# A change to a kernel

A Trainium2 kernel in raw Bass for eight cores. Each change is traced through the code before it is run; then its result is given, and at the end why.

## The inputs

The reference program's inputs, by name, type and shape, before any split over the cores:

~~~text
L0_attn_hidden_states: float32 [2, 512, 512]
L0_attn_w_qa: float32 [512, 192]
L0_attn_g_qa: float32 [192]
L0_attn_w_qb: float32 [192, 6144]
L0_attn_w_kva: float32 [512, 128]
L0_attn_g_kva: float32 [64]
L0_attn_w_kvb: float32 [64, 8192]
L0_attn_w_o: float32 [4096, 512]
L0_ffn_lora_A: float32 [8, 16, 512]
L0_ffn_lora_B: float32 [8, 512, 16]
L0_ffn_W: float32 [512, 512]
L0_ffn_bias: float32 [512]
L0_ffn_lora_weights: float32 [8]
L0_c: float32 [2, 512]
L0_wmod: float32 [512, 3072]
~~~

## The kernel

This version passes the check below. Parts that the changes do not touch are left out, as marked.

~~~python
from contextlib import ExitStack
import numpy as np
import concourse.bass as bass
from concourse import mybir
CORES = 8
B, S, H = 2, 512, 512
NH = 32
QR, KVR, RD, ND, VD = 192, 64, 64, 128, 128
P = 128
KT = S // P
HC = H // P
QRB = QR - P
LAT = QR + KVR + RD
WQ_COLS = QR + KVR
GH = 4
G = NH // GH
SECTIONS = 6
SCALING = (ND + RD) ** -0.5
EPS_LN, EPS_RMS = 1e-5, 1e-6
SHIFT_A, SCALE_A, GATE_A, SHIFT_B, SCALE_B, GATE_B = range(SECTIONS)
WARM_UP = 16
KEEP_WARM = 3
KEEP_WARM_EARLY = 4
KEEP_WARM_LATE = 5
PIECES = (slice(0, H // 2), slice(H // 2, 3 * H // 4), slice(3 * H // 4, H))
T_LAG = 3
WO_LAG = 7
O_LAG = 10
PROBS = 6
RAW_WQ = 3
WO_RING = 6
W_RING = 4
EARLY_ABSORB = 4
ABSORBED_IN = {3: 4, 5: 5, 11: 6, 15: 7}
GATE_A_AT, GATE_B_AT = 6, 19
GATE_STEPS = (7, 10, 14), (20, 22, 27)
SUM_AT = {GATE_A: 0, SHIFT_B: 1, GATE_B: 2, SCALE_B: 0}
SUMMED_IN = {GATE_A: (-2, -1, 0, 0), SHIFT_B: (10, 11, 11, 12), GATE_B: (15, 15, 18, 18), SCALE_B: (23, 26, 30, 31)}
def build(nc, x, c_col, w_lat, g_lat_q, g_lat_k, wq_pack, rope_pack, wv_pack, wo_pack, w_mod,
          lora_a, lora_b, lora_w, w_ffn, bias, ident_in, rope_q, rope_k, out):
    fp32 = mybir.dt.float32
    f32r = mybir.dt.float32r
    ALU = mybir.AluOpType
    ACT = mybir.ActivationFunctionType
    AX_X = mybir.AxisListType.X
    ctx = ExitStack()
    with ctx:
        def sb(name, shape, dt=fp32, where=ctx):
            return where.enter_context(nc.sbuf_tensor(name, shape, dt))
        def sem(name):
            return ctx.enter_context(nc.semaphore(name))
        ident = sb("ident", [P, P])
        x_own = sb("x_own", [P, H])
        ropeq = sb("ropeq", [P, 2, RD])
        ropek = sb("ropek", [P, 2, KT, RD])
        gq = sb("gq", [P, 2])
        gk = sb("gk", [P, KVR])
        bias_b = sb("bias_b", [P, H])
        c_in = sb("c_in", [P, HC])
        e_col = sb("e_col", [P, HC])
        s_col = sb("s_col", [P, HC])
        ones = sb("ones", [P, P])
        mod_col = sb("mod_col", [P, 4, HC])
        stats = sb("stats", [P, KT, 6])
        mv = sb("mv", [P, KT, 2])
        sd = sb("sd", [P, KT])
        rs = sb("rs", [P, KT])
        shift = sb("shift", [P, KT])
        table = sb("table", [P, 1])
        eps_ln = sb("eps_ln", [P, 1])
        wm = sb("wm", [P, HC, H])
        mod_sum = sb("mod_sum", [P, 3, H])
        gates = sb("gates", [P, 2, H])
        kt_hi = sb("kt_hi", [P, S], f32r)
        kt_lo = sb("kt_lo", [P, S], f32r)
        kc = sb("kc", [P, KT, P], f32r)
        qa_hi = sb("qa_hi", [P, P], f32r)
        qa_lo = sb("qa_lo", [P, P], f32r)
        qb_hi = sb("qb_hi", [P, P], f32r)
        qb_lo = sb("qb_lo", [P, P], f32r)
        wq_in = sb("wq_in", [P, RAW_WQ, GH, WQ_COLS])
        rope_in = sb("rope_in", [P, RAW_WQ, 2, GH, RD])
        wh = sb("wh", [P, W_RING, 2, GH, P], f32r)
        wl = sb("wl", [P, W_RING, GH, P], f32r)
        first = ExitStack()
        x_rest = sb("x_rest", [P, KT - 1, H], where=first)
        xn = sb("xn", [P, KT, H], where=first)
        h_t = sb("h_t", [P, HC, S], where=first)
        w_l = sb("w_l", [P, HC, LAT], where=first)
        kp = sb("kp", [P, KT, P], where=first)
        k_raw = sb("k_raw", [P, KT, RD], where=first)
        k_rot = sb("k_rot", [P, KT, RD], where=first)
        sq_k = sb("sq_k", [P, KT, KVR], where=first)
        first.close()
        pt_hi = sb("pt_hi", [P, 2, KT, GH, P], f32r)
        pt_lo = sb("pt_lo", [P, 2, KT, GH, P], f32r)
        q_tok = sb("q_tok", [P, 2 * P])
        ssq = sb("ssq", [P, 1 + KT])
        nrm = sb("nrm", [P, 1 + KT])
        rms = sb("rms", [P, 1 + KT])
        qs = sb("qs", [P, GH, P])
        q_cos = sb("q_cos", [P, GH, RD])
        q_sin = sb("q_sin", [P, GH, RD])
        q_hi = sb("q_hi", [P, 2, GH * P], f32r)
        q_lo = sb("q_lo", [P, 2, GH * P], f32r)
        neg_max = sb("neg_max", [P, PROBS])
        row_sum = sb("row_sum", [P, PROBS])
        row_rec = sb("row_rec", [P, PROBS])
        x_sb = sb("x_sb", [P, GH * P])
        wv_in = sb("wv_in", [P, 2, GH, VD])
        v_hi = sb("v_hi", [P, 2, GH * P], f32r)
        v_lo = sb("v_lo", [P, 2, GH * P], f32r)
        wo_in = sb("wo_in", [P, 2, GH, H])
        early_mod = ExitStack()
        wm_a = sb("wm_a", [P, 2, HC, H], where=early_mod)
        early_mod.close()
        wo_hi = sb("wo_hi", [P, WO_RING, H], f32r)
        wo_lo = sb("wo_lo", [P, WO_RING, H], f32r)
        lora_a_sb = sb("lora_a_sb", [P, HC, P])
        lora_b_sb = sb("lora_b_sb", [P, H])
        lora_w_sb = sb("lora_w_sb", [P, 1])
        w_ffn_sb = sb("w_ffn_sb", [P, HC, H])
        lora_h = sb("lora_h", [P, P])
        late = ExitStack()
        x2 = sb("x2", [P, H], where=late)
        xn2 = sb("xn2", [P, H], where=late)
        h2 = sb("h2", [P, HC, P], where=late)
        y = sb("y", [P, H], where=late)
        late.close()
        probs = sb("probs", [P, PROBS, S])
        ps = [ctx.enter_context(nc.psum_tensor(f"ps{i}", [P, S], fp32)) for i in range(8)]
        s_bank, t_bank, pv_bank, q_bank, v_bank, o_bank = ps[0:2], ps[2:4], ps[4], ps[5], ps[6], ps[7]
        turn_bank, q_lat_bank, mod_bank = ps[0:4], ps[4], ps[5]
        kv_bank, kt_bank = (ps[6], ps[2]), ps[0:2]
        ld_c, ld_ident, ld_lat_q, ld_lat_k, ld_rope, ld_gain, ld_bias, ld_lora, ld_ffn, stored = (
            sem(n) for n in ("ld_c", "ld_ident", "ld_lat_q", "ld_lat_k", "ld_rope", "ld_gain", "ld_bias", "ld_lora", "ld_ffn",
                             "stored"))
        ld_x = [sem(f"ld_x{t}") for t in range(KT)]
        ld_mod = [[sem(f"ld_mod{s}_{k}") for k in range(HC)] for s in range(SECTIONS)]
        ld_wq, ld_rw, ld_wvo = ([sem(f"{n}{g}") for g in range(G)] for n in ("ld_wq", "ld_rw", "ld_wvo"))
        dve_step, pool_step = sem("dve_step"), sem("pool_step")
        ones_ready, e_ready, silu_ready, shift_ready, var_ready, sd_ready, xn_act, xn_dve, turned, mod_done, mod_ready = (
            sem(n) for n in ("ones_ready", "e_ready", "silu_ready", "shift_ready", "var_ready", "sd_ready", "xn_act", "xn_dve",
                             "turned", "mod_done", "mod_ready"))
        own_modulated, rest_act, rest_dve = (sem(n) for n in ("own_modulated", "rest_act", "rest_dve"))
        q_lat_done, kv_done, q_squared, k_squared, q_nrm, k_nrm, q_tok_ready, kp_ready, kc_ready = (
            sem(n) for n in ("q_lat_done", "kv_done", "q_squared", "k_squared", "q_nrm", "k_nrm",
                             "q_tok_ready", "kp_ready", "kc_ready"))
        scale_act, scale_added = sem("scale_act"), sem("scale_added")
        scale_summed, k_rope_copied, k_roped = (sem(n) for n in ("scale_summed", "k_rope_copied", "k_roped"))
        q_lat_turned, k_turned, qlat_hi, qlat_lo, kt_hi_ready, kt_lo_ready = (
            sem(n) for n in ("q_lat_turned", "k_turned", "qlat_hi", "qlat_lo", "kt_hi_ready", "kt_lo_ready"))
        absorbed, w_hi_ready, w_lo_ready, rope_hi_ready, rope_lo_ready = (
            sem(n) for n in ("absorbed", "w_hi_ready", "w_lo_ready", "rope_hi_ready", "rope_lo_ready"))
        q_done, q_copied, q_roped, qt_done, q_hi_ready, q_lo_ready = (
            sem(n) for n in ("q_done", "q_copied", "q_roped", "qt_done", "q_hi_ready", "q_lo_ready"))
        s_done, max_ready, exp_done, rec_ready, normed, normed_dve, t_done, t_hi_ready, t_lo_ready = (
            sem(n) for n in ("s_done", "max_ready", "exp_done", "rec_ready", "normed", "normed_dve", "t_done", "t_hi_ready",
                             "t_lo_ready"))
        pv_done, x_ready, v_done, v_hi_ready, v_lo_ready, wo_hi_ready, wo_lo_ready, o_done = (
            sem(n) for n in ("pv_done", "x_ready", "v_done", "v_hi_ready", "v_lo_ready", "wo_hi_ready", "wo_lo_ready",
                             "o_done"))
        chunk_summed = sem("chunk_summed")
        mod2_ready = sem("mod2_ready")
        o_half, w_ffn_gated = sem("o_half"), sem("w_ffn_gated")
        wo_lo_dve, gate_size = sem("wo_lo_dve"), sem("gate_size")
# ... lines 167 to 174 left out
        def slots():
            return range(NH)
        def tokens(t):
            return x_own[:, :] if t == 0 else x_rest[:, t - 1, :]
        def group_in(g):
            return g if 0 <= g < G else None
        def absorb_bank(g):
            return (o_bank, t_bank[1], o_bank, v_bank)[g] if g < EARLY_ABSORB else v_bank
        def key_half(k):
            tiles = slice(2 * k, 2 * k + 2)
            return tiles, slice(2 * k * P, 2 * (k + 1) * P), kv_bank[k][:, 0:2 * P].rearrange("p (t d) -> p t d", d=P)
        def copied_before(i):
            return 2 if GATE_B_AT < i else 0
        def on_vector(i):
            return i >= WO_LAG and i % GH == GH - 1
        def split_on_vector(m):
            return m in (NH - 5, NH - 3, NH - 1)
        def wo_split_by(m):
            before = sum(split_on_vector(n) for n in range(m + 1))
            return (wo_lo_dve, before) if split_on_vector(m) else (wo_lo_ready, m + 1 - before)
        def ffn_bank(k):
            return (t_bank[1], pv_bank, v_bank)[k][:, 0:PIECES[k].stop - PIECES[k].start]
        def queries_by(g):
            return g + 2 if g >= 0 else 0
        def query_part(g, half):
            heads = slice(2 * half, 2 * half + 2) if g == 0 else slice(0, GH)
            return (half + 1 if g == 0 else queries_by(g), heads, slice(heads.start * P, heads.stop * P),
                    q_lat_bank if g == 0 and half else q_bank)
        def values_of(g):
            return v_hi[:, g % 2, :], v_lo[:, g % 2, :]
        def normed_by(i):
            before = sum(on_vector(n) for n in range(i + 1))
            return (normed_dve, before) if on_vector(i) else (normed, i + 1 - before)
        def wait_count(eng, semaphore, count):
            if count > 0:
                eng.wait_ge(semaphore, count)
        @block.sync
        def _(sp):
            def load_wq(g):
                if g >= RAW_WQ:
                    sp.wait_ge(absorbed, g - RAW_WQ + 1)
                    sp.wait_ge(rope_lo_ready, 2 * (g - RAW_WQ + 1))
                sp.dma_start(wq_in[:, g % RAW_WQ], wq_pack[g]).then_inc(ld_wq[g], 16)
                sp.dma_start(rope_in[:, g % RAW_WQ], rope_pack[g]).then_inc(ld_rw[g], 16)
            def load_wo(g):
                if g >= 2:
                    sp.wait_ge(v_done, g - 1)
                    sp.wait_ge(wo_lo_ready, GH * (g - 1))
                sp.dma_start(wv_in[:, g % 2], wv_pack[g]).then_inc(ld_wvo[g], 16)
                sp.dma_start(wo_in[:, g % 2], wo_pack[g]).then_inc(ld_wvo[g], 16)
            def load_mod(section, sections_before):
                wait_count(sp, mod_summed, sections_before)
                for k in range(HC):
                    sp.dma_start(wm[:, k, :], w_mod[section, :, k, :]).then_inc(ld_mod[section][k], 16)
# ... lines 229 to 241 left out
            sp.dma_start(ropek[:, :, :, :], rope_k).then_inc(ld_rope, 16)
            sp.dma_start(ropeq[:, :, :], rope_q).then_inc(ld_rope, 16)
            load_mod(GATE_A, 0)
            for g in range(1, RAW_WQ):
                load_wq(g)
            load_wq(3)
            load_wo(0)
            load_wq(4)
            load_wo(1)
            for g in range(5, G):
                load_wq(g)
            for g in range(2, G):
                if g <= 4:
                    load_mod((SHIFT_B, GATE_B, SCALE_B)[g - 2], g + 1)
                load_wo(g)
                if g == 5:
                    sp.dma_start(bias_b[:, :], bias.partition_broadcast(P)).then_inc(ld_bias, 16)
                    sp.dma_start(lora_a_sb[:, :, :], lora_a).then_inc(ld_lora, 16)
                    sp.dma_start(lora_b_sb[:, :], lora_b).then_inc(ld_lora, 16)
                    sp.dma_start(lora_w_sb[:, :], lora_w).then_inc(ld_lora, 16)
                    sp.dma_start(w_ffn_sb[:, :, :], w_ffn).then_inc(ld_ffn, 16)
            for k, cols in enumerate(PIECES):
                sp.wait_ge(y_ready, k + 1)
                sp.dma_start(out[:, cols], y[:, cols]).then_inc(stored, 16)
            sp.wait_ge(stored, 16 * len(PIECES))
        @block.tensor
        def _(pe):
            mm = nc.tensor.matmul
            turn = nc.tensor.transpose
            def mod_columns(bank, col, place):
                for n in range(HC):
                    last = mm(bank[:, col + n:col + n + 1], mod_sum[:, place, n * P:(n + 1) * P], ones[:, 0:1],
                              start=True, stop=True)
                return last
            def mod_rows(bank, place):
                return mm(bank[:, :], ones[:, :], mod_sum[:, place, :], start=True, stop=True)
            def absorb(g):
                pe.wait_ge(ld_wq[g], 16)
                bank = absorb_bank(g)
                for h in range(GH):
                    mm(bank[:, h * P:h * P + KVR], wq_in[:, g % RAW_WQ, h, 0:P], wq_in[:, g % RAW_WQ, h, QR:WQ_COLS],
                       start=True, stop=True)
                for h in range(GH):
                    last = mm(bank[0:QRB, h * P + KVR:(h + 1) * P], wq_in[:, g % RAW_WQ, h, P:QR],
                              wq_in[:, g % RAW_WQ, h, QR:WQ_COLS], start=True, stop=True)
                last.then_inc(absorbed, 1)
            def query(g, half=0):
                _, heads, cols, bank = query_part(g, half)
                pe.wait_ge(w_hi_ready, 2 * (g + 1))
                pe.wait_ge(w_lo_ready, 2 * (g + 1))
                pe.wait_ge(rope_hi_ready, g + 1)
                pe.wait_ge(rope_lo_ready, 2 * (g + 1))
                if g == 0:
                    pe.wait_ge(qlat_hi, 2)
                    pe.wait_ge(qlat_lo, 2)
                else:
                    pe.wait_ge(q_lo_ready, queries_by(g - 1))
                hi_a = wh[:, g % W_RING, 0, heads].rearrange("p h d -> p (h d)")
                lo_a = wl[:, g % W_RING, heads].rearrange("p h d -> p (h d)")
                hi_lo_b = wh[:, g % W_RING, 1, heads].rearrange("p h d -> p (h d)")
                mm(bank[:, cols], qa_lo[:, :], hi_a, start=True, stop=False)
                mm(bank[:, cols], qa_hi[:, :], lo_a, start=False, stop=False)
                mm(bank[:, cols], qb_lo[:, :], hi_lo_b, start=False, stop=False)
                mm(bank[:, cols], qb_hi[:, :], hi_lo_b, start=False, stop=False)
                mm(bank[:, cols], qa_hi[:, :], hi_a, start=False, stop=True).then_inc(q_done, 1)
            def turn_query(g, half=0):
                count, heads, _, bank = query_part(g, half)
                pe.wait_ge(q_roped, count)
                for h in range(heads.start, heads.stop):
                    last = turn(bank[:, h * P:(h + 1) * P], qs[:, h, :], ident[:, :])
                last.then_inc(qt_done, 1)
            def keep_warm(count, bank=o_bank):
                for _ in range(count):
                    mm(bank[:, 0:P], ones[:, :], ones[:, :], start=True, stop=True)
            def key_latents(t):
                for c in range(HC):
                    last = mm(kv_bank[t // 2][:, t % 2 * P:(t % 2 + 1) * P], h_t[:, c, t * P:(t + 1) * P], w_l[:, c, QR:LAT],
                              start=(c == 0), stop=(c == HC - 1))
                if t % 2:
                    last.then_inc(kv_done, 1)
            def turn_keys(k):
                pe.wait_ge(kp_ready, k + 1)
                pe.wait_ge(k_roped, k + 1)
                for t in range(2):
                    last = turn(kt_bank[k][:, t * P:(t + 1) * P], kp[:, 2 * k + t, :], ident[:, :])
                last.then_inc(k_turned, 1)
            pe.wait_ge(ones_ready, 1)
            keep_warm(WARM_UP)
            pe.wait_ge(ld_ident, 16)
            def turn_tokens(t):
                pe.wait_ge(xn_act if t < 2 else xn_dve, t + 1 if t < 2 else t - 1)
                for c in range(HC):
                    last = turn(turn_bank[c][:, t * P:(t + 1) * P], xn[:, t, c * P:(c + 1) * P], ident[:, :])
                last.then_inc(turned, 1)
            turn_tokens(0)
            keep_warm(KEEP_WARM_EARLY)
            pe.wait_ge(scale_act, HC)
            pe.wait_ge(scale_added, 1)
            for n in range(HC // 2):
                cols = slice(n * P, (n + 1) * P)
                for k, part in enumerate((mod_sum[:, 0, cols], wm_a[:, 0, 2, cols], wm_a[:, 0, 3, cols])):
                    mm(mod_bank[:, n:n + 1], part, ones[:, 0:1], start=(k == 0), stop=(k == HC - 2))
            pe.wait_ge(scale_summed, 2)
            for n in range(HC // 2, HC):
                mm(mod_bank[:, n:n + 1], mod_sum[:, 0, n * P:(n + 1) * P], ones[:, 0:1], start=True, stop=True)
            keep_warm(KEEP_WARM)
            pe.wait_ge(mod_summed, 2)
            mod_columns(mod_bank, HC, 1).then_inc(mod_done, 1)
            keep_warm(KEEP_WARM)
            pe.wait_ge(ld_lat_q, 16)
            for c in range(HC):
                pe.wait_ge(own_modulated, c + 1)
                last = mm(q_lat_bank[:, 0:QR], h_t[:, c, 0:P], w_l[:, c, 0:QR], start=(c == 0), stop=(c == HC - 1))
            last.then_inc(q_lat_done, 1)
            pe.wait_ge(ld_lat_k, 16)
            key_latents(0)
            for t in range(1, KT):
                turn_tokens(t)
            absorb(0)
            pe.wait_ge(q_tok_ready, 1)
            for j in range(2):
                last = turn(q_bank[:, j * P:(j + 1) * P], q_tok[:, j * P:(j + 1) * P], ident[:, :])
            last.then_inc(q_lat_turned, 1)
            pe.wait_ge(rest_act, 2)
            pe.wait_ge(rest_dve, 2)
            for t in range(1, KT):
                key_latents(t)
            query(0, 0)
            query(0, 1)
            turn_keys(0)
            absorb(1)
            turn_query(0, 0)
            turn_keys(1)
            turn_query(0, 1)
            def scores(i):
                g, h = divmod(i, GH)
                new_queries = h == 0 or (g == 0 and h == 2)
                count = query_part(g, h // 2)[0]
                if new_queries:
                    pe.wait_ge(q_hi_ready, count)
                if i == 0:
                    pe.wait_ge(kt_lo_ready, 1)
# ... lines 384 to 387 left out
                if new_queries:
                    pe.wait_ge(q_lo_ready, count)
                mm(bank[:, :], q_lo[:, g % 2, cols], kt_hi[:, :], start=False, stop=False)
                if i == 0:
                    pe.wait_ge(kt_lo_ready, 2)
                mm(bank[:, :], q_hi[:, g % 2, cols], kt_lo[:, :], start=False, stop=True).then_inc(s_done, 1)
            def turn_probs(i):
                pe.wait_ge(*normed_by(i))
                if i == 1:
                    pe.wait_ge(w_lo_ready, 2 * 2)
                wait_count(pe, t_lo_ready, i - 1)
                for j in range(KT):
                    last = turn(t_bank[i % 2][:, j * P:(j + 1) * P], probs[:, i % PROBS, j * P:(j + 1) * P], ident[:, :])
                last.then_inc(t_done, 1)
            def weigh_latents(g, part):
                if part is pt_hi:
                    pe.wait_ge(t_hi_ready, GH * (g + 1))
                    if g == 0:
                        pe.wait_ge(kc_ready, 2)
                    wait_count(pe, x_ready, g)
                else:
                    pe.wait_ge(t_lo_ready, GH * (g + 1))
                for j in range(KT):
                    last = mm(pv_bank[:, :], kc[:, j, :], part[:, g % 2, j].rearrange("p h q -> p (h q)"),
                              start=(part is pt_hi and j == 0), stop=(part is pt_lo and j == KT - 1))
                last.then_inc(pv_half if part is pt_hi else pv_done, 1)
            def values(g):
                pe.wait_ge(ld_wvo[g], 32)
                pe.wait_ge(x_ready, g + 1)
                wait_count(pe, v_lo_ready, g)
                wait_count(pe, w_lo_ready, 2 * min(G, EARLY_ABSORB + g + 2))
                wait_count(pe, extra_copied, copied_before(GH * (g + 2) + 1))
                for h in range(GH):
                    cols = slice(h * P, (h + 1) * P)
                    last = mm(v_bank[:, cols], wv_in[:, g % 2, h, :], x_sb[:, cols], start=True, stop=True)
                last.then_inc(v_done, 1)
# ... lines 424 to 436 left out
            def project_last_group():
# ... lines 438 to 440 left out
                for k in range(2):
                    pe.wait_ge(exp_done, NH)
                    half = slice(k * H // 2, (k + 1) * H // 2)
                    for h in range(GH):
                        m = NH - GH + h
                        pe.wait_ge(*wo_split_by(m))
                        cols, r = slice(h * P, (h + 1) * P), m % WO_RING
                        bank = s_bank[k][:, 0:H // 2]
                        mm(bank, lo[:, cols], wo_hi[:, r, half], start=(h == 0), stop=False)
                        mm(bank, hi[:, cols], wo_lo[:, r, half], start=False, stop=False)
                        last = mm(bank, hi[:, cols], wo_hi[:, r, half], start=False, stop=(h == GH - 1))
                    last.then_inc(o_half, 1)
            for i in slots():
# ... lines 454 to 527 left out
        def _(dve):
            v = nc.vector
            chain = [0]
            def link(ins):
                chain[0] += 1
                ins.then_inc(dve_step, 1)
                dve.wait_ge(dve_step, chain[0])
            dve.wait_ge(ones_ready, 2)
            dve.wait_ge(e_ready, 1)
            link(v.tensor_scalar(e_col[:, :], e_col[:, :], 1.0, None, ALU.add))
            link(v.reciprocal(e_col[:, :], e_col[:, :]))
            v.tensor_tensor(s_col[:, :], c_in[:, :], e_col[:, :], ALU.mult).then_inc(silu_ready, 1)
            def sum_chunk(place, rows, k, cols=slice(0, H)):
                total = mod_sum[:, place, cols]
                if k == 0:
                    return v.tensor_scalar(total, rows, s_col[:, 0:1], None, ALU.mult)
                return v.scalar_tensor_tensor(total, rows, s_col[:, k:k + 1], total, ALU.mult, ALU.add)
            def norm_tokens(n):
                tiles = (range(1), range(1, KT))[n]
                for t in tiles:
                    dve.wait_ge(ld_x[t], 16)
                    last = v.bn_stats(stats[:, t, :], tokens(t))
                link(last)
                for t in tiles:
                    last = v.bn_aggr(mv[:, t, :], stats[:, t, :])
                last.then_inc(var_ready, 1)
            def norm_scales(n):
                part = (slice(0, 1), slice(1, KT))[n]
                dve.wait_ge(var_ready, n + 1)
                dve.wait_ge(sd_ready, n + 1)
                link(v.reciprocal(rs[:, part], sd[:, part]))
                v.scalar_tensor_tensor(shift[:, part], mv[:, part, 0], -1.0, rs[:, part], ALU.mult,
                                       ALU.mult).then_inc(shift_ready, 1)
            norm_tokens(0)
            norm_scales(0)
            dve.wait_ge(silu_ready, 1)
            for section, place, first_col, done in ((SCALE_A, 0, H // 2, scale_summed), (SHIFT_A, 1, 0, mod_summed)):
                width = (H - first_col) // 2
                for k in range(HC):
                    dve.wait_ge(ld_mod[section][k], 16)
                    for n in range(2):
                        cols = slice(first_col + n * width, first_col + (n + 1) * width)
                        if k > 0:
                            dve.wait_ge(dve_step, chain[0] - 1)
                        last = sum_chunk(place, wm_a[:, place, k, cols], k, cols)
                        if k < HC - 1:
                            last.then_inc(dve_step, 1)
                            chain[0] += 1
                        else:
                            last.then_inc(done, 1)
                            dve.wait_ge(dve_step, chain[0])
            norm_tokens(1)
            norm_scales(1)
            dve.wait_ge(shift_ready, 2)
            for t in range(2, KT):
                v.tensor_scalar(xn[:, t, :], tokens(t), mv[:, t, 0:1], rs[:, t:t + 1],
                                ALU.subtract, ALU.mult).then_inc(xn_dve, 1)
            def absorbed_low(g):
                dve.wait_ge(w_hi_ready, 2 * (g + 1))
                bank = absorb_bank(g)
                parts = bank[:, :].rearrange("p (h a d) -> p a h d", a=2, d=KVR)
                v.tensor_tensor(wl[:, g % W_RING, :, 0:KVR], parts[:, 0], wh[:, g % W_RING, 0, :, 0:KVR].bitcast(fp32),
                                ALU.subtract).then_inc(w_lo_ready, 1)
                v.tensor_tensor(wh[QRB:P, g % W_RING, 1, :, 0:KVR], parts[0:QRB, 1],
                                wh[0:QRB, g % W_RING, 1, :, 0:KVR].bitcast(fp32), ALU.subtract).then_inc(w_lo_ready, 1)
            def rope_query(g, which=0):
                count, heads, _, _ = query_part(g, which)
                dve.wait_ge(q_copied, count)
                def by_head(table):
                    return table.unsqueeze(1).broadcast_to((P, heads.stop - heads.start, table.shape[1]))
                half = RD // 2
                v.tensor_tensor(q_cos[:, heads, :], qs[:, heads, KVR:P], by_head(ropeq[:, 0, :]), ALU.mult)
                v.tensor_tensor(q_sin[:, heads, 0:half], qs[:, heads, KVR + half:P], by_head(ropeq[:, 1, 0:half]),
                                ALU.mult)
                link(v.tensor_tensor(q_sin[:, heads, half:RD], qs[:, heads, KVR:KVR + half],
                                     by_head(ropeq[:, 1, half:RD]), ALU.mult))
                v.tensor_tensor(qs[:, heads, KVR:P], q_cos[:, heads, :], q_sin[:, heads, :], ALU.add).then_inc(q_roped, 1)
            def query_low(g, half=0):
                count, _, cols, bank = query_part(g, half)
                dve.wait_ge(q_hi_ready, count)
                v.tensor_tensor(q_lo[:, g % 2, cols], bank[:, cols], q_hi[:, g % 2, cols].bitcast(fp32),
                                ALU.subtract).then_inc(q_lo_ready, 1)
            def sum_sections(i):
                for n, (section, summed_in) in enumerate(SUMMED_IN.items()):
                    for k in range(HC):
                        if summed_in[k] != i:
                            continue
                        dve.wait_ge(ld_mod[section][k], 16)
                        if k == 0 and section == SCALE_B:
                            dve.wait_ge(gate_ready, 1)
                        if k > 0:
                            dve.wait_ge(chunk_summed, (HC - 1) * n + k)
                        sum_chunk(SUM_AT[section], wm[:, k, :], k).then_inc(chunk_summed if k < HC - 1 else mod_summed, 1)
            dve.wait_ge(q_nrm, 1)
            link(v.tensor_scalar(nrm[:, 0:1], nrm[:, 0:1], QR ** -0.5 / SCALING, EPS_RMS / SCALING, ALU.mult, ALU.add))
            link(v.reciprocal(rms[:, 0:1], nrm[:, 0:1]))
            v.tensor_scalar(q_tok[:, 0:QR], q_lat_bank[:, 0:QR], rms[:, 0:1], None, ALU.mult)
            v.tensor_scalar(q_tok[:, QR:2 * P], q_lat_bank[:, P:QR], rms[:, 0:1], None,
                            ALU.mult).then_inc(q_tok_ready, 1)
            dve.wait_ge(turned, KT)
            dve.wait_ge(mod_ready, 2)
            for c in range(2):
                v.tensor_scalar(h_t[:, c, P:S], turn_bank[c][:, P:S], mod_col[:, 0, c:c + 1],
                                mod_col[:, 1, c:c + 1], ALU.mult, ALU.add).then_inc(rest_dve, 1)
            dve.wait_ge(mod_done, 1)
            sum_sections(-2)
            absorbed_low(0)
            for j, (hi, lo) in enumerate(((qa_hi, qa_lo), (qb_hi, qb_lo))):
                dve.wait_ge(qlat_hi, 2)
                v.scalar_tensor_tensor(lo[:, :], q_bank[:, j * P:(j + 1) * P], gq[:, j:j + 1], hi[:, :].bitcast(fp32),
                                       ALU.mult, ALU.subtract).then_inc(qlat_lo, 1)
            def norm_keys(k):
                tiles, _, lat = key_half(k)
                sums = slice(1 + 2 * k, 3 + 2 * k)
                dve.wait_ge(k_nrm, k + 1)
                link(v.tensor_scalar(nrm[:, sums], nrm[:, sums], KVR ** -0.5, EPS_RMS, ALU.mult, ALU.add))
                link(v.reciprocal(rms[:, sums], nrm[:, sums]))
                for t in range(2):
                    last = v.scalar_tensor_tensor(kp[:, 2 * k + t, 0:KVR], lat[:, t, 0:KVR],
                                                  rms[:, 1 + 2 * k + t:2 + 2 * k + t], gk[:, :], ALU.mult, ALU.mult)
                last.then_inc(kp_ready, 1)
            def keys_low(k):
                _, keys, _ = key_half(k)
                dve.wait_ge(kt_hi_ready, k + 1)
                v.tensor_tensor(kt_lo[:, keys], kt_bank[k][:, 0:2 * P], kt_hi[:, keys].bitcast(fp32),
                                ALU.subtract).then_inc(kt_lo_ready, 1)
            dve.wait_ge(ld_rope, 32)
            norm_keys(0)
            sum_sections(-1)
            norm_keys(1)
            rope_query(0, 0)
            keys_low(0)
            rope_query(0, 1)
            query_low(0, 0)
            keys_low(1)
            query_low(0, 1)
            def finish_gate(kind, step):
                gate, size = gates[:, kind, :], mod_sum[:, SUM_AT[(GATE_A, GATE_B)[kind]], :]
                if step == 0:
                    dve.wait_ge(gate_abs, kind + 1)
                    v.tensor_scalar(gate, (o_bank, v_bank)[kind][:, :], 0.0, 2.0, ALU.is_ge,
                                    ALU.mult).then_inc(extra_copied, 1)
                elif step == 1:
                    v.tensor_scalar(size, size, 0.25, None, ALU.max).then_inc(gate_size, 1)
                else:
                    dve.wait_ge(extra_copied, kind + 1)
                    dve.wait_ge(gate_size, kind + 1)
                    v.scalar_tensor_tensor(gate, gate, -1.0, size, ALU.add, ALU.mult).then_inc(gate_ready, 1)
            def finish_gates(i, steps):
                for kind in range(2):
                    for step in steps:
                        if GATE_STEPS[kind][step] == i:
                            finish_gate(kind, step)
            def normalise(i):
                b = i % PROBS
                dve.wait_ge(exp_done, i + 1)
                v.reciprocal(row_rec[:, b:b + 1], row_sum[:, b:b + 1]).then_inc(rec_ready, 1)
                if on_vector(i):
                    dve.wait_ge(rec_ready, i + 1)
                    v.tensor_scalar(probs[:, b, :], probs[:, b, :], row_rec[:, b:b + 1], None,
                                    ALU.mult).then_inc(normed_dve, 1)
            def probs_low(i):
                g, h = divmod(i, GH)
                dve.wait_ge(t_hi_ready, i + 1)
                v.tensor_tensor(pt_lo[:, g % 2, :, h, :], t_bank[i % 2][:, :].rearrange("p (j q) -> p j q", q=P),
                                pt_hi[:, g % 2, :, h, :].bitcast(fp32), ALU.subtract).then_inc(t_lo_ready, 1)
            def values_low(g):
                hi, lo = values_of(g)
                dve.wait_ge(v_hi_ready, g + 1)
                v.tensor_tensor(lo, v_bank[:, :], hi.bitcast(fp32), ALU.subtract).then_inc(v_lo_ready, 1)
            def wo_low(m):
                dve.wait_ge(wo_hi_ready, m + 1)
                v.tensor_tensor(wo_lo[:, m % WO_RING, :], wo_in[:, m // GH % 2, m % GH, :],
                                wo_hi[:, m % WO_RING, :].bitcast(fp32), ALU.subtract).then_inc(wo_lo_dve, 1)
# ... lines 702 to 737 left out
            dve.wait_ge(o_done, NH - GH)
            link(v.tensor_tensor(x2[:, :], o_bank[:, :], gates[:, 0, :], ALU.mult))
            link(v.tensor_tensor(x2[:, :], x2[:, :], x_own[:, :], ALU.add))
            halves = [slice(k * H // 2, (k + 1) * H // 2) for k in range(2)]
            for k, cols in enumerate(halves):
# ... lines 743 to 748 left out
                dve.wait_ge(dve_step, chain[0])
                v.tensor_tensor(x2[:, cols], x2[:, cols], y[:, cols], ALU.add).then_inc(x2_ready, 1)
            dve.wait_ge(x2_ready, 2)
            link(v.bn_stats(stats[:, 1, :], x2[:, halves[1]]))
            v.bn_aggr(mv[:, 0, :], stats[:, 0:2, :].rearrange("p k s -> p (k s)")).then_inc(var2_ready, 1)
            dve.wait_ge(sd2_ready, 1)
            link(v.reciprocal(rs[:, 0:1], sd[:, 0:1]))
            for k in range(2):
                cols = slice(k * H // 2, (k + 1) * H // 2)
                v.tensor_scalar(xn2[:, cols], x2[:, cols], mv[:, 0, 0:1], rs[:, 0:1], ALU.subtract,
                                ALU.mult).then_inc(xn2_ready, 1)
            dve.wait_ge(turned2, 1)
            dve.wait_ge(mod2_ready, 2)
            for c in range(2):
                v.tensor_scalar(h2[:, c, :], s_bank[0][:, c * P:(c + 1) * P], mod_col[:, 2, c:c + 1],
                                mod_col[:, 3, c:c + 1], ALU.mult, ALU.add).then_inc(h2_dve, 1)
            dve.wait_ge(gate_ready, 2)
            dve.wait_ge(lora_b_ready, 1)
            v.tensor_tensor(lora_b_sb[:, :], lora_b_sb[:, :], gates[:, 1, :], ALU.mult).then_inc(lora_b_ready, 1)
            dve.wait_ge(xb_ready, 1)
            for k, cols in enumerate(PIECES):
                dve.wait_ge(ffn_done, k + 1)
                v.tensor_tensor(y[:, cols], ffn_bank(k), x2[:, cols], ALU.add).then_inc(y_ready, 1)
        @block.scalar
        def _(act):
            a = nc.scalar
            act.wait_ge(ld_c, 16)
            a.activation(e_col[:, :], c_in[:, :], ACT.Exp, scale=-1.0).then_inc(e_ready, 1)
            def deviations(n):
                part = (slice(0, 1), slice(1, KT))[n]
                act.wait_ge(var_ready, n + 1)
                a.activation(sd[:, part], mv[:, part, 1], ACT.Sqrt, bias=eps_ln[:, :]).then_inc(sd_ready, 1)
            def norm_tile(n):
                act.wait_ge(shift_ready, n + 1)
                a.activation(xn[:, n, :], tokens(n), ACT.Identity, scale=rs[:, n:n + 1],
                             bias=shift[:, n:n + 1]).then_inc(xn_act, 1)
            def modulate(chunks, cols, done):
                for c in chunks:
                    a.activation(h_t[:, c, cols], turn_bank[c][:, cols], ACT.Identity, scale=mod_col[:, 0, c:c + 1],
                                 bias=mod_col[:, 1, c:c + 1]).then_inc(done, 1)
            deviations(0)
            norm_tile(0)
            act.wait_ge(silu_ready, 1)
            for k in range(HC):
                act.wait_ge(ld_mod[SCALE_A][k], 16)
                rows = wm_a[:, 0, k, 0:H // 2]
                a.activation(rows, rows, ACT.Copy, scale=s_col[:, k:k + 1]).then_inc(scale_act, 1)
            act.wait_ge(mod_done, 1)
            a.activation(mod_col[:, 0, :], mod_bank[:, 0:HC], ACT.Identity, bias=ones[:, 0:1]).then_inc(mod_ready, 1)
            a.activation(mod_col[:, 1, :], mod_bank[:, HC:2 * HC], ACT.Copy).then_inc(mod_ready, 1)
            act.wait_ge(turned, 1)
            act.wait_ge(mod_ready, 2)
            modulate(range(0, 2), slice(0, P), own_modulated)
            deviations(1)
            modulate(range(2, HC), slice(0, P), own_modulated)
            norm_tile(1)
            def rope_high(g):
                act.wait_ge(ld_rw[g], 16)
                wait_count(act, q_done, queries_by(g - W_RING))
                a.activation(wh[:, g % W_RING, :, :, KVR:P], rope_in[:, g % RAW_WQ], ACT.Copy).then_inc(rope_hi_ready, 1)
            def absorbed_high(g):
                act.wait_ge(absorbed, g + 1)
                wait_count(act, q_done, queries_by(g - W_RING))
                bank = absorb_bank(g)
                parts = bank[:, :].rearrange("p (h a d) -> p a h d", a=2, d=KVR)
                a.activation(wh[:, g % W_RING, 0, :, 0:KVR], parts[:, 0], ACT.Copy).then_inc(w_hi_ready, 1)
                a.activation(wh[0:QRB, g % W_RING, 1, :, 0:KVR], parts[0:QRB, 1], ACT.Copy).then_inc(w_hi_ready, 1)
            def copy_query(g, half=0):
                count, heads, cols, bank = query_part(g, half)
                act.wait_ge(q_done, count)
                wait_count(act, qt_done, queries_by(g - 1))
                a.activation(qs[:, heads, :], bank[:, cols].rearrange("p (h d) -> p h d", d=P),
                             ACT.Copy).then_inc(q_copied, 1)
            def query_high(g, half=0):
                count, _, cols, bank = query_part(g, half)
                act.wait_ge(qt_done, count)
                wait_count(act, s_done, GH * (g - 1))
                a.activation(q_hi[:, g % 2, cols], bank[:, cols], ACT.Copy).then_inc(q_hi_ready, 1)
            act.wait_ge(q_lat_done, 1)
            a.activation(kp[:, 0:2, :].rearrange("p t d -> p (t d)")[:, 0:QR], q_lat_bank[:, 0:QR], ACT.Square, accum_out=ssq[:, 0:1]).then_inc(q_squared, 1)
            act.wait_ge(q_squared, 1)
            a.activation(nrm[:, 0:1], ssq[:, 0:1], ACT.Sqrt).then_inc(q_nrm, 1)
            rope_high(0)
            act.wait_ge(turned, KT)
            modulate(range(2, HC), slice(P, S), rest_act)
            absorbed_high(0)
            act.wait_ge(ld_gain, 32)
            act.wait_ge(q_lat_turned, 1)
            for j, hi in enumerate((qa_hi, qb_hi)):
                a.activation(hi[:, :], q_bank[:, j * P:(j + 1) * P], ACT.Identity,
                             scale=gq[:, j:j + 1]).then_inc(qlat_hi, 1)
            def square_keys(k):
                tiles, _, lat = key_half(k)
                sums = slice(1 + 2 * k, 3 + 2 * k)
                act.wait_ge(kv_done, k + 1)
                a.activation(k_raw[:, tiles, :], lat[:, :, KVR:P], ACT.Copy).then_inc(k_rope_copied, 1)
                for t in range(2):
                    col = 1 + 2 * k + t
                    a.activation(sq_k[:, 2 * k + t, :], lat[:, t, 0:KVR], ACT.Square,
                                 accum_out=ssq[:, col:col + 1]).then_inc(k_squared, 1)
                act.wait_ge(k_squared, 2 * (k + 1))
                a.activation(nrm[:, sums], ssq[:, sums], ACT.Sqrt).then_inc(k_nrm, 1)
            def keys_high(k):
                _, keys, _ = key_half(k)
                act.wait_ge(k_turned, k + 1)
                a.activation(kt_hi[:, keys], kt_bank[k][:, 0:2 * P], ACT.Copy).then_inc(kt_hi_ready, 1)
            square_keys(0)
            square_keys(1)
            copy_query(0, 0)
            keys_high(0)
            copy_query(0, 1)
            rope_high(1)
            query_high(0, 0)
            keys_high(1)
            query_high(0, 1)
            absorbed_high(1)
            a.activation(table[:, :], gq[:, 0:1], ACT.Exp)
            def split_wo(m):
                if m % GH == 0:
                    act.wait_ge(ld_wvo[m // GH], 32)
                wait_count(act, o_done, m - WO_RING + 1)
                a.activation(wo_hi[:, m % WO_RING, :], wo_in[:, m // GH % 2, m % GH, :], ACT.Copy).then_inc(wo_hi_ready, 1)
            def copy_weighed(g):
                act.wait_ge(pv_done, g + 1)
                wait_count(act, v_done, g)
                a.activation(x_sb[:, :], pv_bank[:, :], ACT.Copy).then_inc(x_ready, 1)
            def values_high(g):
                act.wait_ge(v_done, g + 1)
                wait_count(act, o_done, GH * (g - 1))
                a.activation(values_of(g)[0], v_bank[:, :], ACT.Copy).then_inc(v_hi_ready, 1)
            def probs_high(i):
                g, h = divmod(i, GH)
                act.wait_ge(t_done, i + 1)
                if h == 0:
                    wait_count(act, pv_done, g - 1)
                a.activation(pt_hi[:, g % 2, :, h, :], t_bank[i % 2][:, :].rearrange("p (j q) -> p j q", q=P),
                             ACT.Copy).then_inc(t_hi_ready, 1)
# ... lines 886 to 943 left out
        def _(pool):
            gp = nc.gpsimd
            chain = [0]
            def link(ins):
                chain[0] += 1
                ins.then_inc(pool_step, 1)
                pool.wait_ge(pool_step, chain[0])
# ... lines 951 to 954 left out
            pool.wait_ge(scale_act, 2)
            gp.tensor_tensor(total, part[0], part[1], ALU.add).then_inc(scale_added, 1)
            def rope_low(g):
                pool.wait_ge(rope_hi_ready, g + 1)
                raw = rope_in[:, g % RAW_WQ]
                gp.tensor_tensor(wl[:, g % W_RING, :, KVR:P], raw[:, 0], wh[:, g % W_RING, 0, :, KVR:P].bitcast(fp32),
                                 ALU.subtract).then_inc(rope_lo_ready, 1)
                pool.wait_ge(rope_lo_ready, 2 * g + 1)
                gp.tensor_tensor(wh[QRB:P, g % W_RING, 1, :, KVR:P], raw[QRB:P, 1],
                                 wh[QRB:P, g % W_RING, 1, :, KVR:P].bitcast(fp32), ALU.subtract).then_inc(rope_lo_ready, 1)
                pool.wait_ge(rope_lo_ready, 2 * g + 2)
            def rope_keys(k):
                tiles, _, _ = key_half(k)
                half = RD // 2
                pool.wait_ge(k_rope_copied, k + 1)
                gp.tensor_tensor(kp[:, tiles, KVR:P], k_raw[:, tiles, :], ropek[:, 0, tiles, :], ALU.mult)
                gp.tensor_tensor(k_rot[:, tiles, 0:half], k_raw[:, tiles, half:RD], ropek[:, 1, tiles, 0:half], ALU.mult)
                link(gp.tensor_tensor(k_rot[:, tiles, half:RD], k_raw[:, tiles, 0:half], ropek[:, 1, tiles, half:RD],
                                      ALU.mult))
                gp.tensor_tensor(kp[:, tiles, KVR:P], kp[:, tiles, KVR:P], k_rot[:, tiles, :],
                                 ALU.add).then_inc(k_roped, 1)
            rope_low(0)
            pool.wait_ge(ld_rope, 32)
# ... lines 978 to 985 left out
            def wo_low(m):
                pool.wait_ge(wo_hi_ready, m + 1)
                gp.tensor_tensor(wo_lo[:, m % WO_RING, :], wo_in[:, m // GH % 2, m % GH, :],
                                 wo_hi[:, m % WO_RING, :].bitcast(fp32), ALU.subtract).then_inc(wo_lo_ready, 1)
# ... lines 990 to 1007 left out
            pool.wait_ge(ld_bias, 16)
            link(gp.tensor_tensor(bias_b[:, :], bias_b[:, :], gates[:, 1, :], ALU.mult))
            pool.wait_ge(ld_ffn, 16)
            for c in range(HC):
                gp.tensor_tensor(w_ffn_sb[:, c, :], w_ffn_sb[:, c, :], gates[:, 1, :], ALU.mult).then_inc(w_ffn_gated, 1)
            pool.wait_ge(xn2_ready, 2)
            gp.tensor_tensor(x2[:, :], x2[:, :], bias_b[:, :], ALU.add).then_inc(xb_ready, 1)
def rope_tables():
    exponent = np.arange(0, RD, 2, dtype=np.float32) / np.float32(RD)
    inv_freq = np.float32(1.0) / np.power(10000.0, exponent.astype(np.float64)).astype(np.float32)
    angle = np.outer(np.arange(S, dtype=np.float32), inv_freq).astype(np.float32).astype(np.float64)
    cos = np.concatenate([np.cos(angle)] * 2, -1)
    sin = np.concatenate([-np.sin(angle), np.sin(angle)], -1)
    return np.stack([cos, sin]).reshape(2, KT, P, RD).transpose(2, 0, 1, 3).astype(np.float32)
def kernel(**inputs):
    import concourse.bacc as bacc
    from concourse.bass_utils import run_bass_kernel_spmd as run
    a = {name[3:]: np.asarray(value) for name, value in inputs.items()}
    def by_partition(w):
        return w.reshape(-1, P, w.shape[-1]).swapaxes(0, 1)
    w_qb = a["attn_w_qb"].reshape(QR, G, GH, ND + RD)
    w_kvb = a["attn_w_kvb"].reshape(KVR, G, GH, ND + VD)
    rows = np.r_[0:QR, P:QR]
    nope_t = w_qb[..., :ND].transpose(1, 3, 2, 0)
    w_k_t = w_kvb[..., :ND].transpose(1, 3, 2, 0)
    rope = w_qb[rows, :, :, ND:].reshape(2, P, G, GH, RD).transpose(2, 1, 0, 3, 4)
    w_v = w_kvb[np.r_[0:KVR, 0:KVR], :, :, ND:].transpose(1, 0, 2, 3)
    g_qa = a["attn_g_qa"]
    lora_w = a["ffn_lora_weights"]
    shared = {
        "w_lat": by_partition(np.concatenate([a["attn_w_qa"], a["attn_w_kva"]], 1)),
        "g_lat_q": np.stack([g_qa[:P], np.tile(g_qa[P:], 2)], 1),
# ... lines 1040 to 1057 left out
    for core in range(CORES):
# ... lines 1059 to 1069 left out
    args = [nc.dram_tensor(name, value.shape, mybir.dt.from_np(value.dtype), kind="ExternalInput").ap()
            for name, value in in_maps[0].items()]
    out = nc.dram_tensor("out", (P, H), mybir.dt.float32, kind="ExternalOutput").ap()
# ... lines 1073 to 1076 left out
~~~

## The check

Each version is built for the chip and then run in the instruction-level simulator with its race detector on. The run must end, and the outputs must be finite and agree with the reference within bounds. A version can fail by a data race, a semaphore race, a deadlock, NaN or inf, wrong values, a read of memory that it has not written, or a refusal by the build. The simulator fills memory that was never written with NaN and refuses most reads of bytes that still belong to an earlier tile. The race detector takes semaphore waits and drains, with what follows from them, as order. Queue order serves between TensorE's matmuls and transposes, except in the row-tile case below; on another engine it does not order a compute instruction's write after an earlier compute instruction's read, whatever the distance. It also counts as data races, when nothing orders them, two engines on one PSUM bank and 32-partition quadrant, reads included; two matmuls from different row tiles of one tiling mode into one bank and quadrant; and two Pool instructions in which different Q7 cores both read or both write the same 16 partitions, the cores being counted from each operand's start partition. A wait on an engine's compute instruction covers its earlier compute instructions. Most reads of SBUF or PSUM bytes last written under another tensor's name are refused, padding included.

## Change 1, to the kernel above

~~~diff
--- before.py
+++ after.py
@@ -99,7 +99,6 @@
         nrm = sb("nrm", [P, 1 + KT])
         rms = sb("rms", [P, 1 + KT])
         qs = sb("qs", [P, GH, P])
-        q_cos = sb("q_cos", [P, GH, RD])
         q_sin = sb("q_sin", [P, GH, RD])
         q_hi = sb("q_hi", [P, 2, GH * P], f32r)
         q_lo = sb("q_lo", [P, 2, GH * P], f32r)
@@ -591,17 +590,17 @@
                 v.tensor_tensor(wh[QRB:P, g % W_RING, 1, :, 0:KVR], parts[0:QRB, 1],
                                 wh[0:QRB, g % W_RING, 1, :, 0:KVR].bitcast(fp32), ALU.subtract).then_inc(w_lo_ready, 1)
             def rope_query(g, which=0):
-                count, heads, _, _ = query_part(g, which)
+                count, heads, cols, bank = query_part(g, which)
                 dve.wait_ge(q_copied, count)
+                raw = bank[:, cols].rearrange("p (h d) -> p h d", d=P)
                 def by_head(table):
                     return table.unsqueeze(1).broadcast_to((P, heads.stop - heads.start, table.shape[1]))
                 half = RD // 2
-                v.tensor_tensor(q_cos[:, heads, :], qs[:, heads, KVR:P], by_head(ropeq[:, 0, :]), ALU.mult)
-                v.tensor_tensor(q_sin[:, heads, 0:half], qs[:, heads, KVR + half:P], by_head(ropeq[:, 1, 0:half]),
-                                ALU.mult)
-                link(v.tensor_tensor(q_sin[:, heads, half:RD], qs[:, heads, KVR:KVR + half],
-                                     by_head(ropeq[:, 1, half:RD]), ALU.mult))
-                v.tensor_tensor(qs[:, heads, KVR:P], q_cos[:, heads, :], q_sin[:, heads, :], ALU.add).then_inc(q_roped, 1)
+                v.tensor_tensor(q_sin[:, heads, 0:half], raw[:, :, KVR + half:P], by_head(ropeq[:, 1, 0:half]), ALU.mult)
+                link(v.tensor_tensor(q_sin[:, heads, half:RD], raw[:, :, KVR:KVR + half], by_head(ropeq[:, 1, half:RD]),
+                                     ALU.mult))
+                link(v.tensor_tensor(raw[:, :, KVR:P], raw[:, :, KVR:P], by_head(ropeq[:, 0, :]), ALU.mult))
+                v.tensor_tensor(qs[:, heads, KVR:P], raw[:, :, KVR:P], q_sin[:, heads, :], ALU.add).then_inc(q_roped, 1)
             def query_low(g, half=0):
                 count, _, cols, bank = query_part(g, half)
                 dve.wait_ge(q_hi_ready, count)
@@ -817,7 +816,7 @@
                 count, heads, cols, bank = query_part(g, half)
                 act.wait_ge(q_done, count)
                 wait_count(act, qt_done, queries_by(g - 1))
-                a.activation(qs[:, heads, :], bank[:, cols].rearrange("p (h d) -> p h d", d=P),
+                a.activation(qs[:, heads, 0:KVR], bank[:, cols].rearrange("p (h d) -> p h d", d=P)[:, :, 0:KVR],
                              ACT.Copy).then_inc(q_copied, 1)
             def query_high(g, half=0):
                 count, _, cols, bank = query_part(g, half)
~~~

### Trace

1. Hunks, in order.
 - Hunk 1 removes the SBUF tensor `q_cos` (4·64·4 = 1024 bytes per partition), which lies before `q_sin`.
 - Hunk 2 rewrites `rope_query`. `raw` is a view of `bank[:, cols]` (ps[5], or ps[4] for group 0 half 1). The three products read it. The cosine product is written back into it, and the last add reads it into `qs[:, heads, KVR:P]`. There is one more `link` on `dve_step`.
 - Hunk 3 makes `copy_query` on ScalarE write only `qs[:, heads, 0:KVR]`; its waits and `q_copied` stay.

2. Does losing 1024 bytes shift any aliased buffers against each other? The `first` tensors take x_rest 6144 + xn 8192 + h_t 8192 + w_l 5120 + kp 2048 + k_raw 1024 + k_rot 1024 + sq_k 1024 = 32768 bytes. Over them lie `pt_hi` 16384 and `pt_lo` 16384, again 32768. `q_tok` and everything after it begin past that region, so `q_cos` overlapped nothing and the early buffers have the same successors as before. `wm_a` (16384) lies under `wo_hi` (12288) and the first part of `wo_lo`. The `late` tensors (8192) lie under `probs` (12288). Each pair moves down by the same 1024 bytes. The aliasing is unchanged and space only shrinks.

3. Are there readers of `q_cos` left? The printed uses were the first product and the last add, and both are replaced. No other printed line names it.

4. Shapes. For g=0, which=0: count 1, heads 0:2, cols 0:256, bank `q_bank`; `raw` is [128, 2, 128]. For which=1: count 2, heads 2:4, cols 256:512, bank `q_lat_bank` (ps[4]), with the same shape. For g=3: count 5, heads 0:4, cols 0:512, `raw` [128, 4, 128]. For g=7: count 9, same shape. `raw` is indexed `[:, :, ...]` because `cols` already selects the heads, while `q_sin` and `qs` are indexed by `heads`; both give the same head count. `by_head(ropeq[:, 0, :])` is [P, heads, 64], matching `raw[:, :, 64:128]`. The halves are 32 wide on all sides.

5. Operand legality. Each product has one PSUM input (`raw`) and one SBUF input (`ropeq`). The add has `raw` from PSUM and `q_sin` from SBUF. The Trainium skill's PSUM page allows VectorE at most one tensor input from PSUM and 4-byte writes there; the banks are fp32, so the in-place product is legal. All operands start at partition 0, and no instruction here has two SBUF tensor inputs, so the quadrant hang cannot arise.

6. Values. The rotated halves come from `raw[KVR+half:P]` and `raw[KVR:KVR+half]`, the same columns that the old code read from the copy in `qs`. They hold the fp32 that the copy moved. The cosine product is the same multiplication, rounded to fp32 in PSUM instead of SBUF. The sum is the same.

7. Does the in-place product destroy data that a sine product still needs? Product A reads columns 96:128 without an increment, and product B reads 64:96 under `link`. The wait on B's `dve_step` covers A. Only then does the third instruction write 64:128, and its own `link` holds the add until that write is complete. The add also needs A's and B's `q_sin`, covered by the first wait. Both the write after read and the read after write are fenced.

8. ScalarE against VectorE on ps[5]: `copy_query` reads the bank and increments `q_copied` on completion, and VectorE begins with `dve.wait_ge(q_copied, count)`. ScalarE's next printed read of that bank is `query_high(g)`, after `act.wait_ge(qt_done, count)`. That follows `turn_query`, which follows `q_roped`. With real numbers in group 0: `query_high(0, 0)` waits qt_done ≥ 1, which needs q_roped ≥ 1, so the half 0 add is done. While `rope_query(0, 1)` works in ps[4], ScalarE may run `query_high(0, 0)` in ps[5], a different bank. `keys_high` uses ps[0:2].

9. TensorE against VectorE: `query(0, 1)` writes ps[4] while half 0 is roped in ps[5]. `turn_keys` writes ps[0] and ps[1], and `absorb(1)` writes ps[3]. `turn_query` waits `q_roped` at count before it overwrites the bank, and that increment sits on the add, the last reader. Group 0 half 1 uses ps[4], also `pv_bank`: `weigh_latents(0)` waits for `t_hi_ready` 4, which depends on scores that need q_lo_ready for half 1, so it is far behind the rope. Slot lines 454 to 527 are left out, so the use of ps[5] by an unseen matmul cannot be checked; the transposed queries must live in that bank until `query_low` in any case.

10. Earlier reads of the banks against the new VectorE write. For g≥1, `query_low(g-1)` read ps[5]. Its `q_lo_ready` is waited by `query(g)`, then q_done, the ScalarE copy and q_copied lead back to VectorE. For g=0 half 0, the `qlat_lo` reads are waited by `pe.wait_ge(qlat_lo, 2)`. For half 1, the `q_tok` reads of ps[4] lead to `q_tok_ready`, which TensorE waits before its transposes and queries; the ScalarE Square read leads through q_squared and q_nrm to the same point.

11. Does dropping the ScalarE write of `qs[..., KVR:P]` remove an order for the VectorE write there? The reader is `turn_query(g-1)`. `copy_query(g)` still waits `qt_done` at `queries_by(g-1)`: for g=1 that is 2, for g=7 it is 8. VectorE waits on the copy after that, so the write follows the transposes. `q_sin` reuse goes through the same path: add(g-1), q_roped, transposes, qt_done, copy, q_copied. Group 0's two halves use disjoint heads.

12. Are all of `qs` written before the transposes? Columns 0:64 come from ScalarE, 64:128 from the add. `q_roped` implies `q_copied`, so both halves are complete, under the name `qs`, with no NaN left.

13. Accumulation bits: VectorE writes change none of them. The next `query` starts with `start=True`, which overwrites, and the transposes follow the add as they did before. The changed columns of the bank are wholly overwritten by the transposes, so no stale rotated value reaches `query_high`.

14. Semaphore count: the extra `link` adds 9 increments to `dve_step` over the run, and `chain[0]` follows them. Printed later waits use `chain[0]`, not constants. Each added wait is on the instruction just issued by the same engine, so it cannot block a cycle. Only VectorE increments `dve_step` in the printed code.

15. Weighing. The riskiest new access is the in-place PSUM product: it could clobber sine inputs or share a bank with another engine. The first danger is closed by `link` on the second sine product, the second by `dve.wait_ge(q_copied, count)` before it and `pe.wait_ge(q_roped, count)` after it. What remains is the unseen slot code. The forecast is a pass.

Verdict before the run: it passes the check (chance of passing: 93 in 100).

### Result

The version passed the check. It also gave the right result on a Trainium2 chip.

## Why change 1 passed

A near version failed with a data race:

~~~text
PsumBankConflict: PSUM bank conflict (core 0): DVE READ(ps5) and the earlier Activation READ(ps5) both use PSUM bank 5, partitions 0-31, and nothing orders them: the earlier instruction is Activation instruction #33 and engine DVE is only synchronized with Activation instructions through #32.
Prior Instruction I-1811 : ACT Activation wait:S[q_done]>=1 out=[dt.float32@qs_set:[[512, 128], [128, 2], [1, 64]]] in=[dt.float32@ps5_set:[[512, 128], [128, 2], [1, 64]], 0, 1, 0] func=ActivationFunctionType.Copy  update:S[q_copied]++1
[cut]
~~~

From that version to this one:

~~~diff
--- before.py
+++ after.py
@@ -306,5 +306,4 @@
             def turn_query(g, half=0):
                 count, heads, _, bank = query_part(g, half)
-                pe.wait_ge(q_copied, count)
                 pe.wait_ge(q_roped, count)
                 for h in range(heads.start, heads.stop):
@@ -593,6 +592,5 @@
             def rope_query(g, which=0):
                 count, heads, cols, bank = query_part(g, which)
-                dve.wait_ge(q_done, count)
-                wait_count(dve, qt_done, queries_by(g - 1))
+                dve.wait_ge(q_copied, count)
                 raw = bank[:, cols].rearrange("p (h d) -> p h d", d=P)
                 def by_head(table):
~~~

The easiest place to break was the move of VectorE's products from the SBUF copy `qs` to the PSUM bank `raw`. `copy_query` on ScalarE reads the same bank, so the two engines must take turns even where both only read. The check's text counts two engines on one bank and 32-partition quadrant as a race, reads included. The Trainium skill's PSUM page reports ScalarE-read with VectorE-read collisions measured on trn2.

`dve.wait_ge(q_copied, count)` keeps the turns: `q_copied` rises when the copy completes, and only then do the products start. The near version waited for `q_done` there, the count that also releases `copy_query`, so both engines could be in the bank at once. Its message names a DVE read of ps5 against I-1811, a ScalarE Copy of 2 heads by 64 columns waiting on `S[q_done]>=1`. That matches `copy_query(0, 0)`; the VectorE partner is likely a product of `rope_query(0, 0)`. DVE was synchronized only through Activation #32, one short of #33.

The near version's `pe.wait_ge(q_copied, count)` in `turn_query` guarded only the transposes. Its removal is safe, because `q_roped` now follows `q_copied`. Inside VectorE, the first `link` orders both sine reads before the in-place cosine write, and the second orders that write before the add. `pe.wait_ge(q_roped, count)` then guards the overwrite by the transposes.

The trace in hindsight. The forecast was right. Step 8 decided it, with the `q_copied` wait between the ScalarE read and VectorE's work in the bank; steps 7 and 9 closed the fences inside VectorE and before the transposes. The recounts hold: 32768 bytes on both sides of the early overlay, 1024 bytes saved, counts 5 and 9 for groups 3 and 7, and 9 more `dve_step` increments for nine rope calls. That last count assumes one call for each later group, made in slot code that is left out. Step 9 left the use of ps[5] by unseen matmuls open. The pass settles it for the checker, and the correct chip run supports it.

To carry over. When an engine's source moves from an SBUF copy to the PSUM bank that another engine is copying, check that it waits for the copy's completion and not only for the matmul's, since two reads of one bank and quadrant also conflict. Where a product is written back in place, check that every earlier read of those columns has been waited for.
